# A change to a kernel

A Trainium2 kernel in raw Bass for eight cores. Each change is traced through the code before it is run; then its result is given, and at the end why.

## The inputs

From the reference program:

~~~python
kernel_name = 'mk_decoder_preln_d2_seqx_r4_160f4c'
~~~

The reference program's inputs, by name, type and shape, before any split over the cores:

~~~text
x: float32 [8, 256, 256]
ctx_768: float32 [8, 256, 192]
mask_BxS2_bk0: bool [8, 256]
L0_attn_in_proj_w: float32 [1024, 256]
L0_attn_conv_w: float32 [512, 4]
L0_attn_conv_b: float32 [512]
L0_attn_x_proj_w: float32 [96, 512]
L0_attn_dt_proj_w: float32 [512, 64]
L0_attn_dt_proj_b: float32 [512]
L0_attn_A_log: float32 [512, 16]
L0_attn_D: float32 [512]
L0_attn_conv_w_b: float32 [512, 4]
L0_attn_conv_b_b: float32 [512]
L0_attn_x_proj_w_b: float32 [96, 512]
L0_attn_dt_proj_w_b: float32 [512, 64]
L0_attn_dt_proj_b_b: float32 [512]
L0_attn_A_b_log: float32 [512, 16]
L0_attn_D_b: float32 [512]
L0_attn_out_proj_w: float32 [256, 512]
L0_xattn_ln1_g: float32 [256]
L0_xattn_ln1_b: float32 [256]
L0_xattn_ln2_g: float32 [192]
L0_xattn_ln2_b: float32 [192]
L0_xattn_Wq: float32 [256, 256]
L0_xattn_bq: float32 [256]
L0_xattn_Wk: float32 [192, 256]
L0_xattn_bk: float32 [256]
L0_xattn_Wv: float32 [192, 256]
L0_xattn_bv: float32 [256]
L0_xattn_Wo: float32 [256, 256]
L0_xattn_bo: float32 [256]
L0_ffn_weight: float32 [256, 256]
L1_attn_W_DQ: float32 [256, 32]
L1_attn_b_DQ: float32 [32]
L1_attn_W_UQ: float32 [32, 1024]
L1_attn_b_UQ: float32 [1024]
L1_attn_W_DKV: float32 [256, 32]
L1_attn_b_DKV: float32 [32]
L1_attn_W_UK: float32 [32, 1024]
L1_attn_b_UK: float32 [1024]
L1_attn_W_UV: float32 [32, 1024]
L1_attn_b_UV: float32 [1024]
L1_attn_W_QR: float32 [32, 256]
L1_attn_b_QR: float32 [256]
L1_attn_W_KR: float32 [256, 32]
L1_attn_b_KR: float32 [32]
L1_attn_W_O: float32 [1024, 256]
L1_attn_b_O: float32 [256]
L1_xattn_ln_x_g: float32 [192]
L1_xattn_ln_x_b: float32 [192]
L1_xattn_ln_l_g: float32 [256]
L1_xattn_ln_l_b: float32 [256]
L1_xattn_qn_g: float32 [64]
L1_xattn_kn_g: float32 [64]
L1_xattn_Wq: float32 [256, 256]
L1_xattn_Wkv: float32 [512, 192]
L1_xattn_Wlkv: float32 [512, 256]
L1_xattn_Wo: float32 [256, 256]
L1_xattn_bo: float32 [256]
L1_ffn_U1: float32 [256, 64]
L1_ffn_V1: float32 [64, 1024]
L1_ffn_b1: float32 [1024]
L1_ffn_U2: float32 [1024, 64]
L1_ffn_V2: float32 [64, 256]
L1_ffn_b2: float32 [256]
~~~

## The kernel

This version passes the check below. Parts that the changes do not touch are left out, as marked.

~~~python
from contextlib import ExitStack
import concourse.bass as bass
from concourse import mybir
F32 = mybir.dt.float32
U8 = mybir.dt.uint8
BF16 = mybir.dt.bfloat16
ALU = mybir.AluOpType
ACT = mybir.ActivationFunctionType
AX_X = mybir.AxisListType.X
P = 128
NCORES = 8
SEQ, DM = 256, 256
T = SEQ // P
EPS = 1e-5
BANK = 512
DIN, NSTATE, TAPS, RANK = 512, 16, 4, 64
CH = DIN // P
W = CH * SEQ
PAD = TAPS - 1
ROW = PAD + SEQ + PAD
XD = RANK + 2 * NSTATE
ONES_ROW = XD
C_CONVW, C_CONVB, C_D, C_ALOG = 0, CH * TAPS, CH * TAPS + CH, CH * TAPS + 2 * CH
# ... lines 24 to 33 left out
NH, DK, LAT, ROPE = 8, 128, 32, 32
KEYW = LAT + ROPE + 1
QROW = 64
DH = 64
H1 = DM // DH
FF, LR = 1024, 64
MASKED = -1e30
PAIRS = NH // 2
QUADS = PAIRS + H1
COLS = {}
# ... lines 44 to 59 left out
GROUPS = {"head": HEAD, "inproj": INPROJ, "proj": PROJ, "context": CONTEXT, "layers": LAYERS}
# ... lines 61 to 78 left out
def carve(region, shapes):
    views, at = {}, 0
    for name, shape in shapes:
        n = columns(shape)
        view = region[0:shape[0], at:at + n]
        if len(shape) == 3:
            view = view.rearrange("p (a b) -> p a b", a=shape[1])
        elif len(shape) == 4:
            view = view.rearrange("p (a b c) -> p a b c", a=shape[1], b=shape[2])
        views[name] = view
        at += n
    return views
def chunks(ap):
# ... lines 92 to 98 stand in the diff
    decay_ready inject_ready injected scanned c_mm read_dve read_pool y_summed
    spare_mm spare_saved gate_ready gated gated_turned gated_act gated_dve k1c_mm k1c_saved v1c_saved k1c_turned k1c_t_saved outproj_mm
# ... lines 101 to 110 stand in the diff
        def sb(name, shape, dt=F32):
            return stack.enter_context(nc.sbuf_tensor(name, shape, dt))
        s = {n: stack.enter_context(nc.semaphore(n)) for n in SEMAPHORES}
        region = {g: sb(f"{g}_sb", [P, group_columns(g)]) for g in GROUPS}
        w = {}
        for g, shapes in GROUPS.items():
            w.update(carve(region[g], shapes))
        ident, cols, in_x, in_z, xp_w, dt_w, out_w = (w[n] for n in "ident cols in_x in_z xp_w dt_w out_w".split())
        lcols, ctx_sb, wk0, wv0, wq0, wq0t, wo0, wkv1 = (w[n] for n in "lcols ctx wk0 wv0 wq0 wq0t wo0 wkv1".split())
        wf, w_dq, w_kv, uq_t, uk_t, uv_t, w_o, fold_q = (w[n] for n in "wf w_dq w_kv uq_t uk_t uv_t w_o fold_q".split())
        wq1, wlkv1, wo1, u1, v1w, u2, v2w = (w[n] for n in "wq1 wlkv1 wo1 u1 v1w u2 v2w".split())
        rows = sb("rows", [P, NROWS])
        mask_u8 = sb("mask_u8", [1, SEQ], U8)
# ... lines 124 to 137 left out
        xdbl = sb("xdbl", [P, 2, SEQ])
        bt = sb("bt", [P, 2, T, 2 * NSTATE])
        b_region = sb("b_region", [P, NSTATE * SEQ])
# ... lines 141 to 154 left out
        gated = inject[:, 1, :].rearrange("p (t c k) -> p t c k", t=T, c=CH)
# ... lines 156 to 159 left out
        c_norm = sb("c_norm", [P, T, DC])
        c0_t = sb("c0_t", [P, 2, SEQ])
        c1_t = sb("c1_t", [P, 2, SEQ])
        context_kv = carve(sb("context_kv", [P, 4 * SEQ]), (("k0_t", (P, 2, SEQ)), ("v0_t", (P, 2, SEQ))))
# ... lines 164 to 170 stand in the diff
        g_sc = sb("g_sc", [P, 2])
        qb = sb("qb", [P, 2])
        kb_row = sb("kb_row", [1, SEQ])
        k1c = sb("k1c", [P, T, DM])
# ... lines 175 to 180 left out
        var = sb("var_sb", [P, T])
        rstd = sb("rstd_sb", [P, T])
        scales = sb("scales", [P, 4])
        after_soft = {**carve(soft_region, (("buv_rep", (P, NH, P)), ("k_sq", (P, T * DM)))),
# ... lines 185 to 197 stand in the diff
        ckvn = sb("ckvn", [P, T, LAT])
        v1 = sb("v1", [P, 4, DM])
        k_ss = sb("k_ss_sb", [P, 4 * T])
        ms = sb("ms_sb", [P, 2, 4 * T])
        rms = sb("rms_sb", [P, 2, 4 * T])
        q_rms = rms[:, 1, :].rearrange("p (t h) -> p t h", t=T)
        ps = stack.enter_context(nc.psum_tensor("ps", [P, 8 * BANK], F32))
        BK = [ps[:, BANK * i:BANK * (i + 1)] for i in range(8)]
        D = [ps[:, 2 * BANK * i:2 * BANK * (i + 1)] for i in range(4)]
        Y, INJECT = D[0], [D[1], D[2]]
        DT = [D[0], D[2]]
        CB, SPARE = BK[6], BK[7]
# ... lines 210 to 216 stand in the diff
        c_dram = nc.dram_tensor("c_scratch", [2, NPOOL, SEQ], F32, kind="Internal").ap()
        c_in = [[s[f"c_{way}_{g}"] for g in range(len(C_GROUPS))] for way in ("first", "second")]
        def col(name, c=0, n=P):
            at = COLS[name][0] + c
            return lcols[0:n, at:at + 1]
        def row(name, n=DM):
            return rows[:, ROWS[name]:ROWS[name] + n]
        def half(ap, h):
            return ap[:, h * BANK:(h + 1) * BANK]
# ... lines 226 to 235 left out
        def _(sp):
            sp.dma_start(x_sb[:, :, :], dram["x"].rearrange("p (t d) -> p t d", t=T)).then_inc(s["x_in"], 16)
            for g in ("head", "inproj", "proj", "context"):
                sp.dma_start(region[g][:, :], dram[g]).then_inc(s[f"{g}_in"], 16)
# ... lines 240 to 257 left out
        def _(pool):
# ... lines 259 to 324 left out
            pool.tensor_tensor(buv_rep[:, :, :], ones[:, :].unsqueeze(1).broadcast_to([P, NH, P]),
                               lcols[:, COLS["buv"][0]:COLS["buv"][0] + NH].unsqueeze(2).broadcast_to([P, NH, P]), ALU.mult).then_inc(s["buv_rep"], 1)
# ... lines 327 to 330 left out
            def add_bias(n, name):
                pool.wait_ge(s["normed"], T * n + T)
                pool.tensor_tensor(x_sb[:, :, :], x_sb[:, :, :], row(name).unsqueeze(1).broadcast_to([P, T, DM]), ALU.add).then_inc(s["x_biased"], 1)
            def rms_root(k):
                pool.wait_ge(s["ms"], k + 1)
                pool.tensor_tensor(rms[:, k, :], ms[:, k, :], half_c[:, 0:4 * T], ALU.pow).then_inc(s["rms"], 1)
# ... lines 337 to 342 left out
            inverse_root(2)
            pool.wait_ge(s["bias_folded"], 1)
            add_bias(2, "bo")
            inverse_root(3)
# ... lines 347 to 352 stand in the diff
        def _(act):
# ... lines 354 to 360 stand in the diff
                               scale=cols[:, d, C_CONVW + TAPS * c:C_CONVW + TAPS * c + 1]).then_inc(s["conv_first"], 1)
            def conv_silu(d, c):
                act.wait_ge(s["conv_sum"], d * CH + c + 1)
                act.activation(xc[d][:, c, :], xc[d][:, c, :], ACT.Silu).then_inc(s["xc_ready"], 1)
# ... lines 365 to 367 left out
            for c in range(CH):
# ... lines 369 to 376 left out
            act.activation(xdbl[0:XD, 0, :], BK[6][0:XD, 0:SEQ], ACT.Copy).then_inc(s["xdbl_saved"], 1)
# ... lines 378 to 380 left out
            def soft_exp(d, h):
                act.wait_ge(s["sp_abs"], 2 * d + h + 1)
                act.activation(half(soft[d]["exp"], h), half(soft[d]["abs"], h), ACT.Exp, scale=-1.0).then_inc(s["sp_exp"], 1)
# ... lines 384 to 406 left out
            def spare(name):
# ... lines 408 to 416 left out
                elif name in ("k0", "v0"):
                    dst, bias = {"k0": (k0_t, "bk"), "v0": (v0_t, "bv")}[name]
# ... lines 419 to 435 left out
            for step in range(STEPS):
                d, n = divmod(step, NSTATE)
                lo, hi = (1, SEQ) if d == 0 else (0, SEQ - 1)
# ... lines 439 to 448 left out
                for c in range(CH):
                    at = c * NSTATE + state_of(step)
                    if n == 0 and c % 2 == 0:
                        act.wait_ge(s["delta_ready"], 2 * d + c // 2 + 1)
                    last = act.activation(chunks(decay[step % DBUF])[:, c, lo:hi], chunks(delta[d])[:, c, lo:hi], ACT.Exp,
                                          scale=a_neg[:, d, at:at + 1])
                    if step == 0 and c % 2:
# ... lines 456 to 458 left out
                        copy(du_t[0][:, :, 2 * h * P:(2 * h + 2) * P], half(D[1], h).rearrange("p (t e) -> p t e", t=T)).then_inc(s["du_t_saved"], 1)
# ... lines 460 to 462 left out
            act.activation(tern[:, 0, :], wf.rearrange("p c n -> p (c n)"), ACT.Abs, accum_out=scales[:, 0:1]).then_inc(s["abs_done"], 1)
            spare("ternary")
            act.wait_ge(s["gated_turned"], 1)
            copy(gated[:, 0, :, :].rearrange("p c k -> p (c k)"), half(D[2], 0)).then_inc(s["gated_act"], 1)
            act.wait_ge(s["k1c_mm"], 1)
            copy(k1c[:, :, :].rearrange("p t d -> p (t d)"), SPARE)
            act.activation(c_sq[:, :], SPARE, ACT.Square).then_inc(s["k1c_saved"], 1)
            def turned(n, g=None, b=None):
                act.wait_ge(s["turned"], T * n + 1)
                if g is None:
                    act.activation(x_t[:, :, 0:P], BK[4][:, 0:2 * P].rearrange("p (c k) -> p c k", c=2), ACT.Copy).then_inc(s["turned_act"], 1)
                else:
                    act.activation(x_t[:, 0, 0:P], BK[4][:, 0:P], ACT.Identity, scale=col(g), bias=col(b))
                    act.activation(x_t[:, 1, 0:P], BK[4][:, P:2 * P], ACT.Identity, scale=col(g, 1), bias=col(b, 1)).then_inc(s["turned_act"], 1)
# ... lines 477 to 491 stand in the diff
            turned(0)
            for c in range(T):
                act.wait_ge(s["max0"], c + 1)
                act.activation(pe_[:, 0, c * SEQ:(c + 1) * SEQ], BK[c][:, 0:SEQ], ACT.Exp,
                               bias=negm[:, 0, c:c + 1], accum_out=rsum[:, c, 0:1]).then_inc(s["exp0"], 1)
            act.wait_ge(s["p0_turned"], 1)
            act.activation(p_t[:, 0, 0:SEQ], BK[6][:, 0:SEQ], ACT.Copy).then_inc(s["p0_act"], 1)
            act.wait_ge(s["k1c_mm"], 2)
            copy(v1[:, 0:2, :].rearrange("p t d -> p (t d)"), BK[4]).then_inc(s["v1c_saved"], 1)
            turned(1)
            act.wait_ge(s["k1c_turned"], 1)
            copy(k1_t[:, :, 0:SEQ], SPARE.rearrange("p (c k) -> p c k", c=2)).then_inc(s["k1c_t_saved"], 1)
            act.wait_ge(s["fold_mm"], 2)
            prod = BK[2][QROW:QROW + LAT + 1, 0:NH * (LAT + 1)].rearrange("p (h n) -> p h n", h=NH)
            act.activation(fold_v[:, :, :].rearrange("p c n -> p (c n)"), BK[6], ACT.Copy).then_inc(s["fold_saved"], 1)
            turned(2)
            act.activation(fold_q[QROW:QROW + LAT + 1, :, 0:LAT], prod[:, :, 0:LAT], ACT.Copy).then_inc(s["fold_saved"], 1)
            act.activation(fold_q[QROW:QROW + LAT + 1, :, KEYW - 1:KEYW], prod[:, :, LAT:LAT + 1], ACT.Copy).then_inc(s["fold_saved"], 1)
            act.wait_ge(s["cq_mm"], 1)
            act.activation(cq[QROW:QROW + LAT, :], BK[1][QROW:QROW + LAT, 0:SEQ], ACT.Identity,
                           bias=lcols[QROW:QROW + LAT, COLS["bdq"][0]:COLS["bdq"][0] + 1]).then_inc(s["cq_saved"], 1)
            def head_saved(q):
                act.wait_ge(s["head_mm"], q + 1)
                act.activation(qh[:, 2 * q:2 * q + 2, :], half(D[3], q % 2).rearrange("p (h n) -> p h n", h=2), ACT.Copy,
                               scale=sc_mla).then_inc(s["head_saved"], 1)
            def quad_turned(quad):
                act.wait_ge(s["p_turned"], quad + 1)
                if quad >= 2:
                    act.wait_ge(s["pv_mm"], quad - 1)
                act.activation(p_t[:, quad % 2, 0:BANK], turned_in(quad)[:, 0:BANK], ACT.Copy).then_inc(s["pt_act"], 1)
# ... lines 522 to 524 left out
            exps(0, D[0], 4, SEQ)
            head_saved(2)
            exps(1, D[1], 4, SEQ)
            head_saved(3)
            for q in range(PAIRS):
                quad_turned(q)
                if q + 2 < PAIRS:
                    exps(q + 2, D[q % 2], 4, SEQ)
            heads_out(PAIRS)
            turned(3, "lnl_g", "lnl_b")
# ... lines 535 to 555 stand in the diff
            for i, m in enumerate(H_CHUNKS):
                act.wait_ge(s["h_mm"], i + 1)
                act.activation(h_sb[:, m, :], H_BANKS[i][:, 0:SEQ], ACT.Gelu_apprx_tanh,
                               bias=col("b1", m)).then_inc(s["gelu"], 1)
            act.wait_ge(s["qt_mm"], 1)
            act.activation(qt5[:, :], BK[2][:, SEQ:2 * SEQ], ACT.Copy).then_inc(s["qt_saved"], 1)
        @block.tensor
        def _(pe):
            def rows_times(dst, src_t, weight, lo=0, n=DM, kp=(P, P)):
# ... lines 565 to 575 left out
            spin = ones[:, :].bitcast(BF16)
            def keep_warm(n, bank):
                for _ in range(n):
                    pe.matmul(bank[:, 0:SEQ], spin[:, 0:P], spin, start=True, stop=True, skip_group_check=True)
            def turn_rows(banks, src, width=DM):
                for c in range(2):
                    n = min(P, width - c * P)
                    for t in range(T):
                        at = c * SEQ if banks[0] is banks[1] else 0
                        last = pe.transpose(banks[c][0:n, at + t * P:at + (t + 1) * P], src[:, t, c * P:c * P + n], ident[:, :])
                return last
            pe.wait_ge(s["consts"], 2)
            keep_warm(22, BK[6])
            pe.wait_ge(s["head_in"], 16)
            for c in range(2):
                for t in range(T):
                    pe.wait_ge(s["m_normed"], t + 1)
                    last = pe.transpose(BK[6 + c][:, t * P:(t + 1) * P], m_norm[:, t, c * P:(c + 1) * P], ident[:, :])
# ... lines 594 to 600 stand in the diff
                last.then_inc(s["inproj_mm"], 1)
            for t in range(T):
                for c in range(2):
                    last = pe.matmul(half(Y, t), norm_t[:, c, t * P:(t + 1) * P], in_z[:, c, :], start=c == 0, stop=c == 1)
                last.then_inc(s["z_mm"], 1)
            def x_proj(d):
                if d:
                    pe.wait_ge(s["xdbl_saved"], d)
                for c in range(CH):
                    pe.wait_ge(s["xc_ready"], d * CH + c + 1)
                    last = pe.matmul(BK[6][0:XD, 0:SEQ], xp_w[:, d, c, :], xc[d][:, c, :], start=c == 0, stop=c == CH - 1)
                last.then_inc(s["xproj_mm"], 1)
            def dt_proj(dst, d, c):
                return pe.matmul(dst, dt_w[0:ONES_ROW + 1, d, c * P:(c + 1) * P], xdbl[0:ONES_ROW + 1, d, :], start=True, stop=True)
            def b_turned(d):
# ... lines 616 to 618 left out
                for t in range(T):
                    at = (d * T + t) * 2 * NSTATE
                    last = pe.transpose(SPARE[:, at:at + 2 * NSTATE], xdbl[RANK:RANK + 2 * NSTATE, d, t * P:(t + 1) * P],
                                        ident[RANK:RANK + 2 * NSTATE, RANK:RANK + 2 * NSTATE])
                last.then_inc(s["bt_mm"], 1)
# ... lines 624 to 630 stand in the diff
                    last = dt_proj(DT[0][:, c * SEQ:(c + 1) * SEQ], 0, c)
                last.then_inc(s["dt_mm"], 1)
            b_turned(0)
# ... lines 634 to 670 left out
            def c_row(step):
# ... lines 672 to 674 left out
                at = RANK + NSTATE + state_of(step)
# ... lines 676 to 769 left out
            for t in range(T):
                tile_turned(0, t)
                for c in range(2):
                    last = pe.matmul(BK[t][:, 0:SEQ], x_t[:, c, t * P:(t + 1) * P], gq_t[:, c, :], start=False, stop=c == 1,
                                     skip_group_check=True)
# ... lines 775 to 799 left out
            for h in range(NH):
                at = h % 4 * LAT
# ... lines 802 to 804 left out
            for h in range(NH):
                at = h * (LAT + 1)
# ... lines 807 to 829 left out
            pe.wait_ge(s["bias_folded"], 1)
            for t in range(T):
# ... lines 832 to 835 left out
                if t == T - 1:
                    last_q.then_inc(s["cq_mm"], 1)
                    last.then_inc(s["kk_mm"], 1)
            def head(q):
                if q >= 2:
                    pe.wait_ge(s["head_saved"], q - 1)
                for hh in range(2):
                    last = pe.matmul(half(D[3], q % 2)[:, hh * SEQ:(hh + 1) * SEQ], fold_q[QROW:QROW + LAT + 1, 2 * q + hh, :], cq[QROW:QROW + LAT + 1, :], start=True, stop=True)
                last.then_inc(s["head_mm"], 1)
            def score(q):
                if q >= 2:
                    pe.wait_ge(s["pexp"], 4 * (q - 1))
                pe.wait_ge(s["head_saved"], q + 1)
                for c in range(T):
                    for hh in range(2):
                        at = (c * 2 + hh) * SEQ
                        last = pe.matmul(D[q % 2][:, at:at + SEQ], qh[:, 2 * q + hh, c * P:(c + 1) * P], kk[:, :], start=True, stop=True)
                    last.then_inc(s["scored"], 1)
            def turn_p(quad, n, keys):
                if turned_in(quad) is not TB:
                    pe.wait_ge(s["pexp"], quad_rows(quad))
                    keep_warm(3, turned_in(quad))
                elif quad:
# ... lines 859 to 869 stand in the diff
                    pe.wait_ge(s["head_saved"], PAIRS)
                pe.wait_ge(s["pt_dve"], q + 1)
                pe.wait_ge(s["pt_act"], q + 1)
                for kc in range(2):
                    for hh in range(2):
                        h = 2 * q + hh
                        at = h % 4 * LAT
                        last = pe.matmul(BK[6 + h // 4][at:at + LAT, 0:SEQ], ckvn[:, kc, :],
                                         p_t[:, q % 2, (hh * 2 + kc) * SEQ:(hh * 2 + kc + 1) * SEQ], start=kc == 0, stop=kc == 1)
                last.then_inc(s["pv_mm"], 1)
            def attend(turn_quad, score_quad, values_quad, n):
                for q in range(n):
                    if q + 2 < n:
                        score_quad(q + 2)
                    turn_quad(q)
                    if q:
                        values_quad(q - 1)
                values_quad(n - 1)
            def heads_out(k, weight):
                pe.wait_ge(s["o_act"], k + 1)
                pe.wait_ge(s["o_dve"], k + 1)
                for t in range(T):
                    for c in range(2):
                        last = pe.matmul(BK[2 + t][:, 0:DM], o_t[:, c, t * P:(t + 1) * P], weight[:, c, :], start=c == 0, stop=c == 1)
                    last.then_inc(s["out1_mm"], 1)
            keep_warm(2, BK[0])
            pe.wait_ge(s["cq_saved"], 1)
            pe.wait_ge(s["kones"], 3)
            pe.wait_ge(s["fold_saved"], 3)
            head(0)
            head(1)
            pe.wait_ge(s["kk_saved"], 1)
            for t in range(T):
                last = pe.transpose(BK[5][:, t * LAT:(t + 1) * LAT], kk[0:LAT, t * P:(t + 1) * P], ident[0:LAT, 0:LAT])
            last.then_inc(s["ckvn_mm"], 1)
            pe.wait_ge(s["x_added"], 3 * T)
            score(0)
            score(1)
            head(2)
            head(3)
# ... lines 910 to 956 stand in the diff
                    pe.wait_ge(s["pexp"], quad_rows(PAIRS + 3))
                pe.wait_ge(s["pt_dve"], quad + 1)
                pe.wait_ge(s["pt_act"], quad + 1)
                at = h % 2 * DH
                for kc in range(4):
# ... lines 962 to 985 stand in the diff
            keep_warm(2, BK[2])
            for t in range(T):
                tile_turned(4, t)
                for c in range(2):
                    last = pe.matmul(BK[2][:, t * P:(t + 1) * P], u1[:, c, :], x_t[:, c, t * P:(t + 1) * P], start=c == 0, stop=c == 1)
# ... lines 991 to 993 left out
            for i, m in enumerate(H_CHUNKS):
                if i == FF // P - 1:
                    pe.wait_ge(s["gelu"], 1)
                at = i % 2 * LR
                pe.matmul(H_BANKS[i][:, 0:SEQ], v1w[at:at + LR, i // 2 * P:(i // 2 + 1) * P], p5_t[at:at + LR, :],
                          start=True, stop=True).then_inc(s["h_mm"], 1)
            for i, m in enumerate(H_CHUNKS):
                if i % 2 == 0:
                    pe.wait_ge(s["gelu"], i + 2)
                at = i % 2 * LR
                last = pe.matmul(BK[2][at:at + LR, SEQ:2 * SEQ], u2[:, m, :], h_sb[:, m, :], start=i < 2, stop=i >= FF // P - 2)
            last.then_inc(s["qt_mm"], 1)
            pe.wait_ge(s["qt_saved"], 1)
            for t in range(T):
# ... lines 1008 to 1014 stand in the diff
            dve.wait_ge(s["x_in"], 16)
            for t in range(T):
                dve.bn_stats(m_stats[:, t, :], x_sb[:, t, :]).then_inc(s["m_stats"], 1)
# ... lines 1018 to 1021 left out
            dve.tensor_scalar(m_var[:, :], m_moments[:, :, 1], EPS, None, ALU.add).then_inc(s["m_var"], 1)
            dve.wait_ge(s["m_rstd"], 1)
            for t in range(T):
                dve.tensor_scalar(m_norm[:, t, :], x_sb[:, t, :], m_moments[:, t, 0:1], m_rstd[:, t:t + 1],
                                  ALU.subtract, ALU.mult).then_inc(s["m_normed"], 1)
# ... lines 1027 to 1029 left out
            def conv(d, c, pair):
                for k in range(1, TAPS):
                    at = PAD * 2 - k if d else k
# ... lines 1033 to 1040 left out
            def strip(d, k):
                at = SEQ - 1 if d else 0
# ... lines 1043 to 1079 left out
                    dve.tensor_scalar(a_neg[:, :, :], a_exp[:, :, :], -1.0, None, ALU.mult).then_inc(s["a_ready"], 1)
# ... lines 1081 to 1115 left out
            for step in range(STEPS):
# ... lines 1117 to 1122 left out
                if step == 2:
# ... lines 1124 to 1128 left out
                    dve.tensor_scalar(g_sc[:, :], lcols[:, COLS["ln1_g"][0]:COLS["ln1_g"][0] + 2], sc_attn0, None, ALU.mult).then_inc(s["gq_scaled"], 1)
                if step == 4:
                    dve.wait_ge(s["c_rstd"], 1)
                    for t in range(T):
                        dve.tensor_scalar(c_norm[:, t, :], ctx_sb[:, t, :], c_moments[:, t, 0:1], c_rstd[:, t:t + 1],
                                          ALU.subtract, ALU.mult).then_inc(s["c_normed"], 1)
# ... lines 1135 to 1137 left out
            for t in range(T):
                k = STEPS - 1
                dve.tensor_tensor(chunks(readout[:, k % RO, :])[:, :, t * P:(t + 1) * P], chunks(state[k % HBUF])[:, :, t * P:(t + 1) * P],
                                  CB[:, t * P:(t + 1) * P].unsqueeze(1).broadcast_to([P, CH, P]), ALU.mult).then_inc(s["read_dve"], 1)
            dve.wait_ge(s["gate_ready"], 2)
            for t in range(T):
                dve.wait_ge(s["y_summed"], STEPS + t)
                dve.scalar_tensor_tensor(out=half(gated_t, t), in0=half(Y, t), scalar=0.5, in1=half(gate, t), op0=ALU.mult,
                                         op1=ALU.mult).then_inc(s["gated"], 1)
            dve.wait_ge(s["gated_turned"], 2)
            dve.tensor_copy(gated[:, 1, :, :].rearrange("p c k -> p (c k)"), half(D[2], 1)).then_inc(s["gated_dve"], 1)
            dve.memset(kk[LAT + ROPE:P, :], 0.0).then_inc(s["kones"], 1)
            dve.memset(cq[QROW + LAT:QROW + LAT + 1, :], 1.0).then_inc(s["kones"], 1)
# ... lines 1151 to 1159 stand in the diff
                twice = n in (0, 3)
                def normed(t):
                    dve.wait_ge(s["rstd"], T * n + t + 1)
                    dve.tensor_scalar(nrm[:, t, :], x_sb[:, t, :], moments[:, t, 0:1], rstd[:, t:t + 1], ALU.subtract,
                                      ALU.mult).then_inc(s["normed"], 1)
                for t in range(T):
                    if add is not None:
                        add(t)
# ... lines 1168 to 1176 left out
                    dve.tensor_scalar(var[:, t:t + 1], moments[:, t, 1:2], 1.0 + EPS if twice else 1.0, EPS * EPS if twice else EPS,
                                      ALU.mult, ALU.add).then_inc(s["var"], 1)
                normed(1)
            def adder(banks, name, done=0):
                def add(t):
# ... lines 1182 to 1198 left out
            dve.tensor_scalar(scales[:, 1:2], scales[:, 1:2], 1.0 / (DM * DM), EPS, ALU.mult, ALU.max).then_inc(s["scale_step"], 1)
            dve.wait_ge(s["scale_step"], 1)
            dve.tensor_scalar(scales[:, 2:3], scales[:, 1:2], 0.5, None, ALU.mult).then_inc(s["scale_step"], 1)
            dve.tensor_scalar(scales[:, 3:4], scales[:, 1:2], -0.5, None, ALU.mult).then_inc(s["scale_step"], 1)
# ... lines 1203 to 1207 left out
            dve.tensor_scalar(tern[:, 1, :], flat, scales[:, 2:3], scales[:, 1:2], ALU.is_gt, ALU.mult).then_inc(s["tern_step"], 1)
            dve.tensor_scalar(tern[:, 2, :], flat, scales[:, 3:4], scales[:, 1:2], ALU.is_lt, ALU.mult).then_inc(s["tern_step"], 1)
# ... lines 1210 to 1212 left out
            dve.reciprocal(rinv[:, :, 0:1], rsum[:, :, 0:1]).then_inc(s["rinv0"], 1)
            dve.wait_ge(s["c_rms"], 1)
            k_heads = k1c[:, :, :].rearrange("p t (h d) -> p (t h) d", d=DH)
            dve.tensor_tensor(k_heads, k_heads, c_rms[:, :].unsqueeze(2).broadcast_to([P, 4 * T, DH]), ALU.mult).then_inc(s["k1c_normed"], 1)
            dve.wait_ge(s["tern_step"], 2)
            dve.tensor_tensor(flat, tern[:, 1, :], tern[:, 2, :], ALU.subtract).then_inc(s["tern_ready"], 1)
            dve.wait_ge(s["rinv0"], 1)
            dve.wait_ge(s["x_biased"], 1)
            def add_scaled(t):
                dve.wait_ge(s["out0_mm"], t + 1)
                dve.scalar_tensor_tensor(out=x_sb[:, t, :], in0=BK[2 + t][:, 0:DM], scalar=rinv[:, t, 0:1], in1=x_sb[:, t, :],
                                         op0=ALU.mult, op1=ALU.add).then_inc(s["x_added"], 1)
# ... lines 1225 to 1227 left out
            dve.wait_ge(s["fold_mm"], 3)
            dve.wait_ge(s["rows_in"], 16)
            dve.tensor_tensor(row("bo"), BK[3][:, 0:DM], row("bo"), ALU.add).then_inc(s["bias_folded"], 1)
            turned(2)
            dve.wait_ge(s["kk_mm"], 1)
            dve.wait_ge(s["kones"], 3)
            dve.tensor_scalar(kk[0:LAT + ROPE, :], BK[3][0:LAT + ROPE, 0:SEQ], col("bkv", 0, LAT + ROPE), None, ALU.add).then_inc(s["kk_saved"], 1)
# ... lines 1235 to 1262 stand in the diff
                dve.tensor_copy(o_t[:, 1, :], BK[7][:, 0:SEQ]).then_inc(s["o_dve"], 1)
            def quad_turned(quad):
                dve.wait_ge(s["p_turned"], quad + 1)
                if quad >= 2:
                    dve.wait_ge(s["pv_mm"], quad - 1)
                dve.tensor_copy(p_t[:, quad % 2, BANK:2 * BANK], turned_in(quad)[:, BANK:2 * BANK]).then_inc(s["pt_dve"], 1)
            quad_max(0, D[0], 4)
            quad_max(1, D[1], 4)
            quad_norm(0, 4, SEQ)
# ... lines 1272 to 1279 left out
            quad_turned(3)
            heads_summed(PAIRS)
            dve.wait_ge(s["x_biased"], 2)
            layernorm(3, adder(BK[2:4], "out1_mm"))
            turned(3, "lnl_g", "lnl_b")
            dve.wait_ge(s["k_sq"], 1)
            dve.tensor_reduce(k_ss[:, :], k_sq[:, :].rearrange("p (a d) -> p a d", d=DH), AX_X, ALU.add).then_inc(s["k_ss"], 1)
            dve.wait_ge(s["k_ss"], 1)
            dve.tensor_scalar(ms[:, 0, :], k_ss[:, :], 1.0 / DH, 1e-16, ALU.mult, ALU.max).then_inc(s["ms"], 1)
# ... lines 1289 to 1309 stand in the diff
            heads_summed(QUADS)
            dve.wait_ge(s["x_biased"], 3)
            layernorm(4, adder(BK[2:4], "out1_mm", T))
            turned(4)
            dve.wait_ge(s["x_biased"], 4)
            add = adder(BK[4:6], "y_mm")
            for t in range(T):
                add(t)
def quad_rows(quads):
    return 4 * quads if quads <= PAIRS else 4 * PAIRS + 2 * (quads - PAIRS)
# ... lines 1320 to 1393 left out
~~~

## The check

Each version is built for the chip and then run in the instruction-level simulator with its race detector on. The run must end, and the outputs must be finite and agree with the reference within bounds. A version can fail by a data race, a semaphore race, a deadlock, NaN or inf, wrong values, a read of memory that it has not written, or a refusal by the build. The simulator fills memory that was never written with NaN and refuses most reads of bytes that still belong to an earlier tile.

## Change 1, to the kernel above

~~~diff
--- before.py
+++ after.py
@@ -92,7 +92,7 @@
     return ap.rearrange("p (c l) -> p c l", c=CH)
 SEMAPHORES = """x_in head_in inproj_in proj_in context_in layers_in rows_in mask_in
     c_first_0 c_first_1 c_first_2 c_second_0 c_second_1 c_second_2 c_stored out_stored
-    consts pads ones_row diag_ready a_exped a_ready
+    consts pads diag_ready a_exped a_ready
     m_stats m_moments m_var m_rstd m_normed m_turned norm_t_saved
     inproj_mm z_mm conv_first conv_step conv_sum xc_ready xproj_mm xdbl_saved
     bt_mm bt_saved du_turned du_t_saved dt_mm sp_abs sp_exp sp_w sp_corr sp_diff sp_ln delta_ready du_ready strip
@@ -101,10 +101,10 @@
     c_stats c_moments c_var c_rstd c_normed gq_scaled c_ss c_ms c_rms k1c_normed
     stats moments var rstd normed turned turned_act turned_dve
     score0 max0 exp0 rinv0 p0_turned p0_act p0_dve out0_mm x_biased x_added ffn0_mm
-    buv_rep fold_mm fold_saved bias_folded abs_done scale_step tern_step tern_ready mask_ready kones
-    cq_mm cq_saved kk_mm kk_saved ckvn_mm ckvn_saved head_mm head_saved scored maxed max_scaled pexp rinv p_normed p_turned
-    pt_act pt_dve pv_mm o_act o_dve out1_mm heads_made
-    k1l_mm q1_mm v1l_mm v1l_saved k_sq q_sq qss_mm k_ss ms rms k1l_normed k1l_turned q1_saved k1l_act k1l_dve
+    buv_rep fold_mm fold_saved bias_folded abs_done scale_step tern_step tern_ready head_consts kones
+    cq_mm cq_saved kk_mm kk_saved ckvn_mm ckvn_saved head_mm head_saved scored maxed max_scaled pexp rinv p_normed p_normed_pool p_turned
+    pt_act pt_dve pv_mm o_act o_dve out1_mm
+    k1l_mm q1_mm v1l_mm v1l_act v1l_dve k_sq q_sq qss_mm k_ss ms rms k1l_normed k1l_turned q1_saved k1l_act k1l_dve
     gamma_ready p5_mm p5_saved h_mm gelu qt_mm qt_saved y_mm""".split()
 def decoder_kernel(nc, dram):
     with ExitStack() as stack:
@@ -164,7 +164,7 @@
         after_diag = carve(xc_region, (("gq_t", (P, 2, SEQ)), ("vo", (P, T, DM))))
         after_inproj = carve(region["inproj"], (("k1_t", (P, 2, 2 * SEQ)),))
         du_t = [region["inproj"][:, d * W:(d + 1) * W].rearrange("p (t e) -> p t e", t=T) for d in range(2)]
-        after_xproj = carve(region["proj"], (("fold_v", (P, 2, DM)), ("q1_sq", (P, 2, SEQ)), ("mask", (P, SEQ // 2))))
+        after_xproj = carve(region["proj"], (("fold_v", (P, 2, DM)), ("q1_sq", (P, 2, SEQ)), ("mask", (P, SEQ))))
         k0_t, v0_t, gq_t, vo = context_kv["k0_t"], context_kv["v0_t"], after_diag["gq_t"], after_diag["vo"]
         k1_t, fold_v, q1_sq, mask = (after_inproj["k1_t"], *(after_xproj[n] for n in ("fold_v", "q1_sq", "mask")))
         mask_row = mask[0:1, :].bitcast(BF16)
@@ -185,13 +185,14 @@
                       **carve(soft_region[:, 3 * W:], (("tern", (P, 3, 2 * DM)), ("k_n", (P, T, DM))))}
         tern, buv_rep, k_sq, k_n = (after_soft[n] for n in "tern buv_rep k_sq k_n".split())
         after_scan = {**carve(delta_region, (("pe", (P, 2, 1024)), ("p_t", (P, 2, 1024)))),
-                      **carve(b_region, (("h", (P, FF // P, SEQ)), ("qh", (P, NH, SEQ))))}
+                      **carve(b_region, (("h", (P, FF // P, SEQ)), ("qh", (P, NH, SEQ)))),
+                      **carve(b_region[:, FF // P * SEQ:], (("pe_late", (P, 2, 1024)),))}
         after_sums = carve(ro_region, (("nrm", (P, T, DM)), ("x_t", (P, 2, SEQ)), ("cq", (P, SEQ)), ("kk", (P, SEQ)), ("o_t", (P, 2, SEQ)),
                                        ("q1_t", (P, 2, SEQ)), ("p5_t", (P, SEQ)), ("qt5", (P, SEQ))))
         nrm, x_t, cq, kk, o_t, q1_t, p5_t, qt5 = (after_sums[n] for n in "nrm x_t cq kk o_t q1_t p5_t qt5".split())
-        pe_, p_t, h_sb, qh = (after_scan[n] for n in "pe p_t h qh".split())
+        pe_, p_t, h_sb, qh, pe_late = (after_scan[n] for n in "pe p_t h qh pe_late".split())
         gamma = sb("gamma", [P, 1])
-        negm = sb("negm", [P, 2, 4])
+        negm = sb("negm", [P, H1, 4])
         rsum = sb("rsum", [P, T, NH])
         rinv = sb("rinv_sb", [P, T, NH])
         heads_01 = sb("heads_01", [P, 2])
@@ -210,7 +211,11 @@
         xpad = [BK[2 + c][:, 0:ROW] for c in range(CH)]
         TB = D[2]
         def turned_in(quad):
-            return {PAIRS - 1: D[0], QUADS - 1: D[1]}.get(quad, TB)
+            return {PAIRS - 1: D[0], PAIRS + 1: HEAD_BANKS[1], PAIRS + 3: HEAD_BANKS[3]}.get(quad, TB)
+        def pexp_of(quad):
+            return pe_[:, quad % 2, :] if quad < PAIRS + 2 else pe_late[:, quad % 2, :]
+        def negm_of(quad):
+            return negm[:, quad % 2 if quad < PAIRS else quad - PAIRS, :]
         HEAD_BANKS = (D[0], D[1], D[3], D[0])
         H_CHUNKS = [i // 2 + FF // P // 2 * (i % 2) for i in range(FF // P)]
         H_BANKS = [BK[i] for i in (0, 1, 3, 4, 5, 6, 7, 0)]
@@ -347,6 +352,12 @@
             rms_root(0)
             rms_root(1)
             add_bias(3, "bo1")
+            for head in range(H1 - 1):
+                quad = PAIRS + head
+                pool.wait_ge(s["rinv"], quad + 1)
+                for t in range(T):
+                    p_row = pexp_of(quad)[:, t * 2 * SEQ:(t + 1) * 2 * SEQ]
+                    pool.tensor_scalar(p_row, p_row, rinv[:, t, head:head + 1], 1.0, ALU.mult, ALU.mult).then_inc(s["p_normed_pool"], 1)
             inverse_root(4)
             add_bias(4, "b2")
         @block.scalar
@@ -354,7 +365,7 @@
             act.preload_act_table(ACT.Silu)
             act.wait_ge(s["m_turned"], 1)
             act.activation(norm_t[:, 0, :], BK[6][:, 0:SEQ], ACT.Copy).then_inc(s["norm_t_saved"], 1)
-            act.wait_ge(s["pads"], 2 * CH)
+            act.wait_ge(s["pads"], 2 * CH + 1)
             def conv_first(d, c):
                 at = PAD * 2 if d else 0
                 act.activation(xc[d][:, c, :], xpad[c][:, at:at + SEQ], ACT.Identity, bias=cols[:, d, C_CONVB + c:C_CONVB + c + 1],
@@ -477,15 +488,15 @@
             def exps(quad, sp, n, keys):
                 if quad >= PAIRS:
                     act.wait_ge(s["max_scaled"], quad - PAIRS + 1)
-                if quad >= 2:
+                if 2 <= quad < PAIRS + 2:
                     act.wait_ge(s["p_turned"], quad - 1)
                 for r in range(n):
                     if quad < PAIRS:
                         act.wait_ge(s["maxed"], T * quad + r // 2 + 1)
                     c, h = (r // 2, 2 * quad + r % 2) if quad < PAIRS else (r, quad - PAIRS)
                     scale = 1.0 if quad < PAIRS else q_rms[:, c, h:h + 1]
-                    act.activation(pe_[:, quad % 2, r * keys:(r + 1) * keys], sp[:, r * keys:(r + 1) * keys], ACT.Exp, scale=scale,
-                                   bias=negm[:, quad % 2, r:r + 1], accum_out=rsum[:, c, h:h + 1]).then_inc(s["pexp"], 1)
+                    act.activation(pexp_of(quad)[:, r * keys:(r + 1) * keys], sp[:, r * keys:(r + 1) * keys], ACT.Exp, scale=scale,
+                                   bias=negm_of(quad)[:, r:r + 1], accum_out=rsum[:, c, h:h + 1]).then_inc(s["pexp"], 1)
             def heads_out(quads):
                 act.wait_ge(s["pv_mm"], quads)
                 act.activation(o_t[:, 0, :], BK[6][:, 0:SEQ], ACT.Copy).then_inc(s["o_act"], 1)
@@ -535,21 +546,22 @@
             act.wait_ge(s["k1l_mm"], 1)
             act.activation(k_sq[:, :], BK[6], ACT.Square).then_inc(s["k_sq"], 1)
             act.wait_ge(s["q1_mm"], 1)
+            act.activation(q1_sq[:, :, :].rearrange("p c n -> p (c n)"), BK[7], ACT.Square).then_inc(s["q_sq"], 1)
             act.wait_ge(s["gamma_ready"], 1)
             act.activation(q1_t[:, :, :].rearrange("p c n -> p (c n)"), BK[7], ACT.Copy, scale=gamma[:, 0:1]).then_inc(s["q1_saved"], 1)
-            act.activation(q1_sq[:, :, :].rearrange("p c n -> p (c n)"), BK[7], ACT.Square).then_inc(s["q_sq"], 1)
             act.wait_ge(s["v1l_mm"], 1)
-            act.activation(v1[:, 2, :], BK[4][:, 0:DM], ACT.Copy).then_inc(s["v1l_saved"], 1)
+            act.activation(v1[:, 2, :], BK[4][:, SEQ:2 * SEQ], ACT.Copy).then_inc(s["v1l_act"], 1)
             act.wait_ge(s["k1l_turned"], 1)
             act.activation(k1_t[:, 0, SEQ:2 * SEQ], BK[4][:, 0:SEQ], ACT.Copy).then_inc(s["k1l_act"], 1)
             exps(PAIRS, HEAD_BANKS[0], 2, 2 * SEQ)
             exps(PAIRS + 1, HEAD_BANKS[1], 2, 2 * SEQ)
-            for q in range(H1):
-                quad_turned(PAIRS + q)
-                if q + 2 < H1:
-                    exps(PAIRS + q + 2, HEAD_BANKS[q + 2], 2, 2 * SEQ)
+            exps(PAIRS + 2, HEAD_BANKS[2], 2, 2 * SEQ)
+            quad_turned(PAIRS)
+            exps(PAIRS + 3, HEAD_BANKS[3], 2, 2 * SEQ)
+            for h in range(1, H1):
+                quad_turned(PAIRS + h)
+            heads_out(QUADS)
             act.preload_act_table(ACT.Gelu_apprx_tanh)
-            heads_out(QUADS)
             turned(4)
             act.wait_ge(s["p5_mm"], 1)
             act.activation(p5_t[:, :], BK[2][:, 0:SEQ], ACT.Copy).then_inc(s["p5_saved"], 1)
@@ -594,7 +606,7 @@
                 last.then_inc(s["m_turned"], 1)
             pe.wait_ge(s["inproj_in"], 16)
             pe.wait_ge(s["norm_t_saved"], 2)
-            pe.wait_ge(s["pads"], 2 * CH)
+            pe.wait_ge(s["pads"], 2 * CH + 1)
             for m in range(CH):
                 for c in range(2):
                     last = pe.matmul(xpad[m][:, PAD:PAD + SEQ], in_x[:, c, m * P:(m + 1) * P], norm_t[:, c, :], start=c == 0, stop=c == 1)
@@ -624,7 +636,6 @@
             pe.wait_ge(s["proj_in"], 16)
             x_proj(0)
             pe.wait_ge(s["xdbl_saved"], 1)
-            pe.wait_ge(s["ones_row"], 1)
             pe.wait_ge(s["gate_ready"], 2)
             for h in range(2):
                 for c in range(2 * h, 2 * h + 2):
@@ -859,11 +870,16 @@
                     pe.wait_ge(s["pt_dve"], quad)
                     pe.wait_ge(s["pt_act"], quad)
                 for r in range(n):
-                    pe.wait_ge(s["p_normed"], quad_rows(quad) + r + 1)
+                    if PAIRS <= quad < QUADS - 1:
+                        pe.wait_ge(s["p_normed_pool"], (quad - PAIRS) * n + r + 1)
+                    elif quad == QUADS - 1:
+                        pe.wait_ge(s["p_normed"], quad_rows(PAIRS) + r + 1)
+                    else:
+                        pe.wait_ge(s["p_normed"], quad_rows(quad) + r + 1)
                     c, hh = r // (n // 2), r % (n // 2)
                     for kc in range(keys // P):
                         at = (hh * (keys // P) + kc) * SEQ + c * P
-                        last = pe.transpose(turned_in(quad)[:, at:at + P], pe_[:, quad % 2, r * keys + kc * P:r * keys + (kc + 1) * P], ident[:, :])
+                        last = pe.transpose(turned_in(quad)[:, at:at + P], pexp_of(quad)[:, r * keys + kc * P:r * keys + (kc + 1) * P], ident[:, :])
                 last.then_inc(s["p_turned"], 1)
             def values(q):
                 if q == 0:
@@ -910,47 +926,57 @@
             pe.wait_ge(s["ckvn_saved"], 1)
             attend(lambda q: turn_p(q, 4, SEQ), score, values, PAIRS)
             heads_out(0, fold_v)
+            def mask_rows(heads):
+                for c in range(T):
+                    for h in heads:
+                        pe.matmul(HEAD_BANKS[h][:, c * BANK:(c + 1) * BANK], spin[0:1, 1::2], mask_row, start=True, stop=False, skip_group_check=True)
+            def score1(heads, lo, hi):
+                for c in range(T):
+                    for h in heads:
+                        at = h % 2 * DH
+                        last = pe.matmul(HEAD_BANKS[h][:, c * BANK + lo:c * BANK + hi], q1_t[at:at + DH, h // 2, c * P:(c + 1) * P],
+                                         k1_t[at:at + DH, h // 2, lo:hi], start=False, stop=True, skip_group_check=True)
+                        if hi > SEQ and c == T - 1:
+                            last.then_inc(s["scored"], 1)
             keep_warm(16, BK[4])
             turn(3)
-            keep_warm(2, BK[2])
             pe.wait_ge(s["x_added"], 4 * T)
+            pe.wait_ge(s["head_consts"], 2)
+            mask_rows((0, 1))
             for t in range(T):
                 tile_turned(3, t)
                 for c in range(2):
                     last = pe.matmul(BK[6][:, t * DM:(t + 1) * DM], x_t[:, c, t * P:(t + 1) * P], wlkv1[:, c, 0:DM], start=c == 0, stop=c == 1)
             last.then_inc(s["k1l_mm"], 1)
             cols_times(BK[7], wq1, x_t).then_inc(s["q1_mm"], 1)
-            def score1(heads, keys):
-                lo = 0 if keys == "context" else SEQ
-                for c in range(T):
-                    for h in heads:
-                        at = h % 2 * DH
-                        last = pe.matmul(HEAD_BANKS[h][:, c * BANK + lo:c * BANK + lo + SEQ], q1_t[at:at + DH, h // 2, c * P:(c + 1) * P],
-                                         k1_t[at:at + DH, h // 2, lo:lo + SEQ], start=True, stop=keys == "latents", skip_group_check=True)
-                        if keys == "latents" and c == T - 1:
-                            last.then_inc(s["scored"], 1)
-                    if keys == "context":
-                        for h in heads:
-                            pe.matmul(HEAD_BANKS[h][:, c * BANK:c * BANK + SEQ], spin[0:1, 1::2], mask_row, start=False, stop=True, skip_group_check=True)
-            def latent_values(dst, t):
+            for t in range(T):
                 for c in range(2):
-                    last = pe.matmul(dst[:, 0:DM], x_t[:, c, t * P:(t + 1) * P], wlkv1[:, c, DM:2 * DM], start=c == 0, stop=c == 1)
+                    last = pe.matmul(BK[4 + t][:, SEQ:2 * SEQ], x_t[:, c, t * P:(t + 1) * P], wlkv1[:, c, DM:2 * DM], start=c == 0, stop=c == 1)
                 last.then_inc(s["v1l_mm"], 1)
-            latent_values(BK[4], 0)
+            pe.wait_ge(s["head_consts"], 4)
+            pe.wait_ge(s["q_sq"], 1)
             pe.wait_ge(s["q1_saved"], 1)
-            pe.wait_ge(s["mask_ready"], 1)
-            score1((0,), "context")
-            pe.wait_ge(s["k1l_normed"], 1)
-            pe.wait_ge(s["v1l_saved"], 1)
-            turn_rows(BK[4:6], k_n).then_inc(s["k1l_turned"], 1)
-            pe.wait_ge(s["heads_made"], 2)
-            pe.wait_ge(s["q_sq"], 1)
             for t in range(T):
                 for c in range(2):
                     at = (t * 2 + c) * 2
                     last = pe.matmul(BK[7][:, at:at + 2], q1_sq[:, c, t * P:(t + 1) * P], heads_01[:, :], start=True, stop=True)
             last.then_inc(s["qss_mm"], 1)
+            score1((0, 1), 0, SEQ)
+            pe.wait_ge(s["k1l_normed"], 1)
+            pe.wait_ge(s["v1l_act"], 1)
+            pe.wait_ge(s["v1l_dve"], 1)
+            turn_rows(BK[4:6], k_n).then_inc(s["k1l_turned"], 1)
             keep_warm(2, BK[6])
+            pe.wait_ge(s["k1l_act"], 1)
+            score1((0, 1), SEQ, 2 * SEQ)
+            pe.wait_ge(s["ms"], 2)
+            pe.wait_ge(s["k1l_dve"], 1)
+            mask_rows((2,))
+            score1((2,), 0, 2 * SEQ)
+            keep_warm(8, BK[4])
+            pe.wait_ge(s["pexp"], quad_rows(PAIRS + 1))
+            mask_rows((3,))
+            score1((3,), 0, 2 * SEQ)
             def values1(h):
                 quad = PAIRS + h
                 if h == 0:
@@ -962,24 +988,11 @@
                     last = pe.matmul(BK[6 + h // 2][at:at + DH, 0:SEQ], v1[:, kc, h * DH:(h + 1) * DH],
                                      p_t[:, quad % 2, kc * SEQ:(kc + 1) * SEQ], start=kc == 0, stop=kc == 3)
                 last.then_inc(s["pv_mm"], 1)
-            pe.wait_ge(s["k1l_act"], 1)
-            pe.wait_ge(s["k1l_dve"], 1)
-            score1((0,), "latents")
-            score1((1,), "context")
-            score1((1,), "latents")
-            latent_values(BK[4], 1)
-            def score_both(h):
-                if h == 2:
-                    pe.wait_ge(s["ms"], 2)
-                else:
-                    pe.wait_ge(s["pexp"], quad_rows(PAIRS + 1))
-                score1((h,), "context")
-                score1((h,), "latents")
-            def turn_head(h):
-                if h == 0:
-                    pe.wait_ge(s["v1l_saved"], 2)
+            for h in range(H1):
                 turn_p(PAIRS + h, 2, 2 * SEQ)
-            attend(turn_head, score_both, values1, H1)
+                if h:
+                    values1(h - 1)
+            values1(H1 - 1)
             heads_out(1, wo1)
             keep_warm(16, BK[4])
             turn(4)
@@ -1008,7 +1021,7 @@
                 pe.matmul(BK[4 + t][:, 0:DM], qt5[:, t * P:(t + 1) * P], v2w[:, :], start=True, stop=True).then_inc(s["y_mm"], 1)
         @block.vector
         def _(dve):
-            dve.memset(xdbl[ONES_ROW:ONES_ROW + 1, :, :], 1.0).then_inc(s["ones_row"], 1)
+            dve.memset(xdbl[ONES_ROW:ONES_ROW + 1, :, :], 1.0).then_inc(s["pads"], 1)
             for c in range(CH):
                 dve.memset(xpad[c][:, 0:PAD], 0.0).then_inc(s["pads"], 1)
                 dve.memset(xpad[c][:, PAD + SEQ:ROW], 0.0).then_inc(s["pads"], 1)
@@ -1151,9 +1164,10 @@
             dve.wait_ge(s["kones"], 1)
             dve.memset(kk[LAT + ROPE:KEYW, :], 1.0).then_inc(s["kones"], 1)
             dve.wait_ge(s["mask_in"], 16)
-            dve.tensor_scalar(mask_row, mask_u8[:, :], 1.0, -MASKED, ALU.subtract, ALU.mult).then_inc(s["mask_ready"], 1)
+            dve.tensor_scalar(mask_row[:, 0:SEQ], mask_u8[:, :], 1.0, -MASKED, ALU.subtract, ALU.mult).then_inc(s["head_consts"], 1)
+            dve.memset(mask_row[:, SEQ:2 * SEQ], 0.0).then_inc(s["head_consts"], 1)
             for hh in range(2):
-                dve.tensor_reduce(heads_01[:, hh:hh + 1], ident[:, hh * DH:(hh + 1) * DH], AX_X, ALU.add).then_inc(s["heads_made"], 1)
+                dve.tensor_reduce(heads_01[:, hh:hh + 1], ident[:, hh * DH:(hh + 1) * DH], AX_X, ALU.add).then_inc(s["head_consts"], 1)
             dve.scalar_tensor_tensor(out=gamma[:, :], in0=col("qn"), scalar=sc_attn1, in1=col("kn"), op0=ALU.mult,
                                      op1=ALU.mult).then_inc(s["gamma_ready"], 1)
             def layernorm(n, add=None):
@@ -1235,28 +1249,31 @@
             dve.wait_ge(s["ckvn_mm"], 1)
             dve.tensor_copy(ckvn[:, :, :].rearrange("p t d -> p (t d)"), BK[5][:, 0:T * LAT]).then_inc(s["ckvn_saved"], 1)
             def quad_max(quad, sp, n):
-                if quad >= 2:
+                if 2 <= quad < PAIRS:
                     dve.wait_ge(s["pexp"], quad_rows(quad - 1))
                 if quad < PAIRS:
                     for c in range(T):
                         dve.wait_ge(s["scored"], T * quad + c + 1)
                         rows_ = half(sp, c).rearrange("p (r k) -> p r k", k=SEQ)
-                        dve.tensor_reduce(negm[:, quad % 2, 2 * c:2 * c + 2], rows_, AX_X, ALU.max, negate=True).then_inc(s["maxed"], 1)
+                        dve.tensor_reduce(negm_of(quad)[:, 2 * c:2 * c + 2], rows_, AX_X, ALU.max, negate=True).then_inc(s["maxed"], 1)
                 else:
                     head = quad - PAIRS
                     dve.wait_ge(s["scored"], T * PAIRS + head + 1)
-                    dve.tensor_reduce(negm[:, quad % 2, 0:n], sp.rearrange("p (r k) -> p r k", r=n), AX_X, ALU.max, negate=True).then_inc(s["maxed"], 1)
+                    dve.tensor_reduce(negm_of(quad)[:, 0:n], sp.rearrange("p (r k) -> p r k", r=n), AX_X, ALU.max, negate=True).then_inc(s["maxed"], 1)
                     dve.wait_ge(s["maxed"], T * PAIRS + head + 1)
                     dve.wait_ge(s["rms"], 2)
-                    dve.tensor_tensor(negm[:, quad % 2, 0:T], negm[:, quad % 2, 0:T], q_rms[:, :, head], ALU.mult).then_inc(s["max_scaled"], 1)
-            def quad_norm(quad, n, keys):
+                    dve.tensor_tensor(negm_of(quad)[:, 0:T], negm_of(quad)[:, 0:T], q_rms[:, :, head], ALU.mult).then_inc(s["max_scaled"], 1)
+            def quad_inverse(quad):
                 lo, hi = (2 * quad, 2 * quad + 2) if quad < PAIRS else (quad - PAIRS, quad - PAIRS + 1)
                 dve.wait_ge(s["pexp"], quad_rows(quad + 1))
                 dve.reciprocal(rinv[:, :, lo:hi], rsum[:, :, lo:hi]).then_inc(s["rinv"], 1)
+                return lo
+            def quad_norm(quad, n, keys):
+                lo = quad_inverse(quad)
                 dve.wait_ge(s["rinv"], quad + 1)
                 for r in range(n):
                     c, h = r // (n // 2), lo + r % (n // 2)
-                    p_row = pe_[:, quad % 2, r * keys:(r + 1) * keys]
+                    p_row = pexp_of(quad)[:, r * keys:(r + 1) * keys]
                     dve.tensor_scalar(p_row, p_row, rinv[:, c, h:h + 1], None, ALU.mult).then_inc(s["p_normed"], 1)
             def heads_summed(quads):
                 dve.wait_ge(s["pv_mm"], quads)
@@ -1289,21 +1306,21 @@
             dve.wait_ge(s["rms"], 1)
             dve.tensor_tensor(k_n[:, :, :].rearrange("p t (h d) -> p (t h) d", d=DH), BK[6].rearrange("p (a d) -> p a d", d=DH),
                               rms[:, 0, :].unsqueeze(2).broadcast_to([P, 4 * T, DH]), ALU.mult).then_inc(s["k1l_normed"], 1)
+            dve.wait_ge(s["v1l_mm"], 2)
+            dve.tensor_copy(v1[:, 3, :], BK[5][:, SEQ:2 * SEQ]).then_inc(s["v1l_dve"], 1)
+            dve.wait_ge(s["qss_mm"], 1)
+            dve.tensor_scalar(ms[:, 1, :], BK[7][:, 0:4 * T], 1.0 / DH, 1e-16, ALU.mult, ALU.max).then_inc(s["ms"], 1)
             dve.wait_ge(s["k1l_turned"], 1)
             dve.tensor_copy(k1_t[:, 1, SEQ:2 * SEQ], BK[5][:, 0:SEQ]).then_inc(s["k1l_dve"], 1)
-            dve.wait_ge(s["qss_mm"], 1)
-            dve.tensor_scalar(ms[:, 1, :], BK[7][:, 0:4 * T], 1.0 / DH, 1e-16, ALU.mult, ALU.max).then_inc(s["ms"], 1)
             quad_max(PAIRS, HEAD_BANKS[0], 2)
             quad_max(PAIRS + 1, HEAD_BANKS[1], 2)
-            dve.wait_ge(s["v1l_mm"], 2)
-            dve.tensor_copy(v1[:, 3, :], BK[4][:, 0:DM]).then_inc(s["v1l_saved"], 1)
-            quad_norm(PAIRS, 2, 2 * SEQ)
+            quad_inverse(PAIRS)
             quad_max(PAIRS + 2, HEAD_BANKS[2], 2)
-            quad_norm(PAIRS + 1, 2, 2 * SEQ)
+            quad_inverse(PAIRS + 1)
+            quad_max(PAIRS + 3, HEAD_BANKS[3], 2)
             quad_turned(PAIRS)
-            quad_max(PAIRS + 3, HEAD_BANKS[3], 2)
+            quad_inverse(PAIRS + 2)
             quad_turned(PAIRS + 1)
-            quad_norm(PAIRS + 2, 2, 2 * SEQ)
             quad_norm(PAIRS + 3, 2, 2 * SEQ)
             quad_turned(PAIRS + 2)
             quad_turned(PAIRS + 3)
~~~

### Trace

**Step 1. The diff in order.**
- Semaphores: `ones_row`, `mask_ready`, `heads_made` and `v1l_saved` go. `head_consts`, `p_normed_pool`, `v1l_act` and `v1l_dve` arrive.
- `mask` grows from 128 to 256 fp32 columns inside the proj region.
- `pe_late` is laid over `b_region` from column 2048, and `negm` becomes [P, 4, 4].
- `turned_in` maps quad 3 to D[0], quad 5 to D[1], quad 7 to D[0], the rest to TB = D[2]. `pexp_of` and `negm_of` are new.
- Pool normalises quads 4, 5 and 6.
- Scalar: `pads` wait becomes 9, the `exps` guard narrows, `q_sq` moves ahead of `q1_saved`, the v1 latent source moves to BK[4] columns 256:512, and the exps/turned order changes.
- Tensor: `pads` wait 9; `turn_p` waits on Pool; mask rows come first, then scores; both latent value tiles go to BK[4] and BK[5]; new head loop.
- Vector: `xdbl` memset increments `pads`; mask zero half; `quad_inverse` split out; last section reordered.

**Step 2. `pads`.** Vector makes 1 + 2*4 = 9 increments in order, and both readers wait for 9. The Tensor wait precedes `dt_proj`, so the ones row is covered without `ones_row`.

**Step 3. Mask.** `mask[0:1, :].bitcast(BF16)` has 512 elements. Elements 0:256 get 0 or -1e30, and 256:512 get 0.0. `head_consts` reaches 2 after both and 4 after the two `heads_01` reductions, all on Vector. The matmul is [1,128] by [1,512], one bank. The proj layout is in left-out lines, so the extra 128 columns cannot be placed against the weights.

**Step 4. Accumulation.** `mask_rows` has `start=True` over a full bank, which per the Trainium skill's PSUM page clears the bank's bits and then sets them on the written columns. `score1` with `start=False` then adds in columns 0:256 and 256:512. No later start touches banks 0 to 3 before the maxima. For head 3 the mask uses row 0 and the score rows 64:128 in the same bank. The PSUM page warns of two row tiles writing one bank together. The removed code also put row-64 scores and the row-0 mask into the same bank back to back, so this exposure is not introduced here. The sum itself is right.

**Step 5. Banks for the first scores.** Banks 2 and 3 held the head outputs, and `x_added` >= 8 comes before `mask_rows((0, 1))`. Bank 0/1 use by quad 3 ended with `pt_dve`/`pt_act` >= 4, which `values(3)` awaited.

**Step 6. Latent values.** Tile 0 goes to BK[4], tile 1 to BK[5], columns 256:512, after both `tile_turned(3, t)`. ACT reads the first after `v1l_mm` >= 1, Vector the second after >= 2. `turn_rows` waits `v1l_act` and `v1l_dve`. The qss matmul into BK[7] waits for `q_sq` and `q1_saved`. Both are covered.

**Step 7. `scored`.** Quads 0 to 3 give 8. Heads 0 and 1 give 9 and 10, head 2 gives 11, head 3 gives 12, matching `T * PAIRS + head + 1`. Head 2 writes D[3] after `ms` >= 2, hence after the bank 6 and 7 readers. Head 3 writes D[0] after `pexp` >= 18, when quad 4 has been exponentiated.

**Step 8. `pe_late` and `negm`.** `pe_late` covers columns 2048:4096, exactly 2*1024, over `qh`. `qh` was last read by `score(3)`, and quad 6's exp follows `scored` 11, later on PE. `h` ends at 2048. Quads 4 and 5 still use `pe_` and wait `p_turned` >= 3 and 4. `negm` slots 0 and 1 are reused after quad 3's inverse waited `pexp` 16; slots 2 and 3 have no previous user in these lines.

**Step 9. Pool.** Head 0 waits `rinv` >= 5, scales two 512-column rows and makes `p_normed_pool` 2. PE expects (4-4)*2+r+1 = 1, 2. Quad 6 expects 5, 6. Quad 7 expects `p_normed` 17, 18 from Vector. All operands are in SBUF. The queue stands after `add_bias(3)` and before `inverse_root(4)`, so no cycle appears.

**Step 10. Deadlock.** ACT runs exps 4, 5, 6, turned 4, exps 7. PE issues all scores before `turn_p(4)`. Vector reaches `quad_max(7)` before `quad_turned(4)`. `values1(0)` waits `pexp` 22, met by exps(6), which precedes ACT's turned 4. The chain advances.

**Step 11. `turn_p` with the new banks.** The untouched head reads `if turned_in(quad) is not TB:` then `pe.wait_ge(s["pexp"], quad_rows(quad))` and `keep_warm(3, turned_in(quad))`. `quad_rows(quad)` counts rows of quads before this one.
- Quad 3: waits 12; D[0] held quad 2. Covered.
- Quad 7: waits 22, but D[0] now holds quad 7's own scores, which need 24. Does something else order it? `turn_p(6)` waited `pt_act` >= 6, meaning ACT's `quad_turned(5)`, issued after exps(7). ACT is FIFO, so those reads are over.
- Quad 5: waits 18, but D[1] holds quad 5's own scores, whose exps raise `pexp` to 19 and 20.

**Step 12. Is quad 5 ordered otherwise?** Before it, PE ran `turn_p(4)`: `pt_dve` and `pt_act` >= 4, and `p_normed_pool` >= 2. The last leads back to `rinv` 5 and then `pexp` 18 only. `values1(0)`, which waits for `pexp` 22, comes after `turn_p(5)`. The `p_normed_pool` >= 3 wait, which implies 20, stands after `keep_warm`. So three matmuls with `start=True` write BK[2][:, 0:256] with nothing ordering them after ACT's row-0 Exp of `HEAD_BANKS[1]`, which reads BK[2][:, 0:512]. Vector's maximum of D[1] is safe, because it precedes inverse 4.

**Step 13. How close.** ACT's row 0 of quad 5 follows `pexp` 18 directly, while PE's path passes a reciprocal, two Pool operations and eight transposes. The values may survive by time, but no semaphore orders the pair. The former map put quad 5 in TB and quad 7 in D[1], where quad 5's rows were covered by 22.

**Step 14. Weighing.** Counts, shapes and progress hold in the printed lines. The remaining fault is the warm-up write into bank 2 against the scores quad 5's Exp still reads. It is an unordered PSUM access on every schedule, so the race detector should report it before any wrong value. Doubt remains only if timing separation satisfies the detector. The forecast is a data race.

Verdict before the run: it fails with a data race (chance of passing: 14 in 100).

### Result

The version failed with a data race.

~~~text
PsumBankConflict: PSUM bank conflict (core 0): PE WRITE(ps) and the earlier Activation READ(ps) both use PSUM bank 2, partitions 0-31, and nothing orders them: the earlier instruction is Activation instruction #231 and engine PE is only synchronized with Activation instructions through #230.
Prior Instruction I-687 : ACT Activation wait:S[p_turned]>=4 out=[dt.float32@delta_region_set+1024:[[4096, 128], [1, 512]], dt.float32@rsum_set+1:[[16, 128], [1, 1]]] in=[dt.float32@ps_set+1024:[[4096, 128], [1, 512]], dt.float32@negm_set+4:[[16, 128], [1, 1]], dt.float32@rms_sb_set+9:[[16, 128], [1, 1]], 0] func=ActivationFunctionType.Exp  update:S[pexp]++1
Current Instruction I-1900 :  PE Matmult wait:S[pexp]>=18 out=[dt.float32@ps_set+1024:[[4096, 128], [1, 256]]] in=[dt.bfloat16@ones_set:[[256, 128], [1, 256]], dt.bfloat16@ones_set:[[256, 128], [1, 128]]] start_tensor_calc=True stop_tensor_calc=True tile_size=(128, 128) tile_position=(0, 0) 
~~~

## Trying a fix

Steps 11 and 12 found it: I-1900 is the first `keep_warm` matmul of `turn_p(5)`, waiting only for `pexp` 18, and I-687 is row 0 of quad 5's Exp reading bank 2. The repair must wait for `pexp` 20 before the warm-up, and 24 for quad 7.

~~~diff
--- before.py
+++ after.py
@@ -865,5 +865,5 @@
             def turn_p(quad, n, keys):
                 if turned_in(quad) is not TB:
-                    pe.wait_ge(s["pexp"], quad_rows(quad))
+                    pe.wait_ge(s["pexp"], quad_rows(quad + 1))
                     keep_warm(3, turned_in(quad))
                 elif quad:
~~~

The wait becomes 16, 20 and 24 for quads 3, 5 and 7, so every Exp read of the target banks is over. No cycle can arise: the normalised rows awaited just below already depend on those same counts. The remaining risk is a later fault that this one hid, in `p_t`, `pe_late` or the output banks; the printed waits cover these, so a pass is likely. Chance of passing: 88 in 100.

The patched version passed the check.

The run confirms that the new threshold orders quad 5's warm-up after its Exps; the patched version was not run on a chip. It cures the fault with more order than needed. "must wait for `pexp` 20" is too strong: 19 covers bank 2, the only bank the warm-up writes, and `pt_act` 6 already covered quad 7. Quad 3 gives up the overlap of its warm-up with its own Exps, which read D[1].

## Why change 1 failed

The deciding rule comes from the message and the Trainium skill's PSUM page: a TensorE write and a ScalarE read of one bank and quadrant must not overlap. Before the change D[1] was the target of quad 7, whose wait for 22 covered quad 5's rows up to 20. On a chip the reciprocal, two Pool operations and eight transposes likely let the Exp finish first, but nothing guarantees it (not run).

The trace in hindsight. The forecast was right, and steps 11 and 12 decided it. The result settles step 14's doubt: separation in time does not satisfy the detector. Step 11's finding that quad 7 is covered recounts correctly, so its higher wait in the patched version is extra. Step 3 left the proj layout open because its lines are not printed; the patched version keeps the larger mask and passes. Step 4's row-0 and row-64 writes into one bank also remain, and the simulator pass settles nothing about them on a chip.

To carry over. When a change moves a PSUM destination onto banks that hold the same stage's own input, find what orders the first write after the last read of each bank written, warm-up matmuls before the data wait included. Where no other wait does so, recount the guard's threshold for that reader.
